# Staging of the third layer norm's rows in the full `xn` buffer, with chunked stores and a split, delayed statistics chain on GpSimd

A Trainium2 kernel in raw Bass, reviewed for correctness before it was run.

## The reference

~~~python
import numpy as np
import jax
import jax.numpy as jnp
def _softmax(x, axis=-1):
    return jax.nn.softmax(x, axis=axis)
def _gelu(x):
    return jax.nn.gelu(x, approximate=True)
def _silu(x):
    return jax.nn.silu(x)
def _sigmoid(x):
    return jax.nn.sigmoid(x)
def _layernorm(x, axis=-1, eps=1e-05):
    m = jnp.mean(x, axis=axis, keepdims=True)
    v = jnp.var(x, axis=axis, keepdims=True)
    return (x - m) / jnp.sqrt(v + eps)
def _scatter_add(tgt, idx, src, axis=0):
    return tgt.at[idx].add(src)
def _segment_sum(src, seg, n):
    return jax.ops.segment_sum(src, seg, n)
kernel_name = 'mk_macaron_d1_jaxref_r8_f735e7'
def setup_inputs(seed: int=0):
    np.random.seed(seed)
    _w = jnp.asarray
    def _L0_attn_setup():
        import jax, jax.numpy as jnp
        import numpy as np
        D_MODEL = 128
        N_HEADS = 16
        D_HEAD = D_MODEL // N_HEADS
        EPS = 1e-06
        B, N = (1, 256)
        def _phi(x):
            return jax.nn.elu(x) + 1.0
        def _split_heads(y, b, n):
            return y.reshape(b, n, N_HEADS, D_HEAD).transpose(0, 2, 1, 3)
        key = jax.random.key(seed)
        ks = jax.random.split(key, 10)
        s = 1.0 / np.sqrt(D_MODEL)
        return {'x': jax.random.normal(ks[0], (B, N, D_MODEL), dtype=jnp.float32), 'mask': jnp.tril(jnp.ones((N, N), dtype=bool)), 'Wq': jax.random.normal(ks[1], (D_MODEL, D_MODEL), dtype=jnp.float32) * s, 'bq': jax.random.normal(ks[2], (D_MODEL,), dtype=jnp.float32) * s, 'Wk': jax.random.normal(ks[3], (D_MODEL, D_MODEL), dtype=jnp.float32) * s, 'bk': jax.random.normal(ks[4], (D_MODEL,), dtype=jnp.float32) * s, 'Wv': jax.random.normal(ks[5], (D_MODEL, D_MODEL), dtype=jnp.float32) * s, 'bv': jax.random.normal(ks[6], (D_MODEL,), dtype=jnp.float32) * s, 'Wo': jax.random.normal(ks[7], (D_MODEL, D_MODEL), dtype=jnp.float32) * s, 'bo': jax.random.normal(ks[8], (D_MODEL,), dtype=jnp.float32) * s}
    _L0_attn_in = _L0_attn_setup()
    def _L0_ffn_setup():
        import jax, jax.numpy as jnp
        import numpy as np
        NUM_EXPERTS = 8
        TOP_K = 2
        B, S, D, DF = (4, 256, 128, 512)
        key = jax.random.key(seed)
        ks = jax.random.split(key, 5)
        scale_in = 1.0 / np.sqrt(D)
        scale_ff = 1.0 / np.sqrt(DF)
        return {'x': jax.random.normal(ks[0], (B, S, D), dtype=jnp.float32), 'Wg': jax.random.normal(ks[1], (D, NUM_EXPERTS), dtype=jnp.float32) * scale_in, 'W1': jax.random.normal(ks[2], (NUM_EXPERTS, D, DF), dtype=jnp.float32) * scale_in, 'b1': jnp.zeros((NUM_EXPERTS, DF), dtype=jnp.float32), 'W2': jax.random.normal(ks[3], (NUM_EXPERTS, DF, D), dtype=jnp.float32) * scale_ff, 'b2': jnp.zeros((NUM_EXPERTS, D), dtype=jnp.float32)}
    _L0_ffn_in = _L0_ffn_setup()
    _d = {'L0_attn_x': _L0_attn_in['x'], 'L0_attn_mask': _L0_attn_in['mask'], 'L0_attn_Wq': _L0_attn_in['Wq'], 'L0_attn_bq': _L0_attn_in['bq'], 'L0_attn_Wk': _L0_attn_in['Wk'], 'L0_attn_bk': _L0_attn_in['bk'], 'L0_attn_Wv': _L0_attn_in['Wv'], 'L0_attn_bv': _L0_attn_in['bv'], 'L0_attn_Wo': _L0_attn_in['Wo'], 'L0_attn_bo': _L0_attn_in['bo'], 'L0_ffn_Wg': _L0_ffn_in['Wg'], 'L0_ffn_W1': _L0_ffn_in['W1'], 'L0_ffn_b1': _L0_ffn_in['b1'], 'L0_ffn_W2': _L0_ffn_in['W2'], 'L0_ffn_b2': _L0_ffn_in['b2']}
    _x0 = _d['L0_attn_x']
    _d['L0_attn_x'] = jax.random.normal(jax.random.fold_in(jax.random.key(seed), 1), (1, 2048, 128), dtype=_x0.dtype)
    del _x0
    return _d
def reference(L0_attn_x, L0_attn_mask, L0_attn_Wq, L0_attn_bq, L0_attn_Wk, L0_attn_bk, L0_attn_Wv, L0_attn_bv, L0_attn_Wo, L0_attn_bo, L0_ffn_Wg, L0_ffn_W1, L0_ffn_b1, L0_ffn_W2, L0_ffn_b2):
    def _L0_attn_ref(x, mask, Wq, bq, Wk, bk, Wv, bv, Wo, bo):
        import jax, jax.numpy as jnp
        import numpy as np
        D_MODEL = 128
        N_HEADS = 16
        D_HEAD = D_MODEL // N_HEADS
        EPS = 1e-06
        B, N = (1, 256)
        def _phi(x):
            return jax.nn.elu(x) + 1.0
        def _split_heads(y, b, n):
            return y.reshape(b, n, N_HEADS, D_HEAD).transpose(0, 2, 1, 3)
        b, n, _ = x.shape
        q = _phi(_split_heads(x @ Wq.T + bq, b, n))
        k = _phi(_split_heads(x @ Wk.T + bk, b, n))
        v = _split_heads(x @ Wv.T + bv, b, n)
        kv = jnp.einsum('bhnd,bhne->bhnde', k, v)
        kv_prefix = jnp.cumsum(kv, axis=2)
        k_prefix = jnp.cumsum(k, axis=2)
        numer = jnp.einsum('bhnd,bhnde->bhne', q, kv_prefix)
        denom = jnp.einsum('bhnd,bhnd->bhn', q, k_prefix)[..., None]
        out_heads = numer / (denom + EPS)
        merged = out_heads.transpose(0, 2, 1, 3).reshape(b, n, D_MODEL)
        return merged @ Wo.T + bo
    def _L0_ffn_ref(x, Wg, W1, b1, W2, b2):
        import jax, jax.numpy as jnp
        import numpy as np
        NUM_EXPERTS = 8
        TOP_K = 2
        B, S, D, DF = (4, 256, 128, 512)
        gate_logits = jnp.einsum('bsd,de->bse', x, Wg)
        top_w, top_i = jax.lax.top_k(gate_logits, TOP_K)
        top_w = jax.nn.softmax(top_w.astype(jnp.float32), axis=-1).astype(x.dtype)
        onehot = jax.nn.one_hot(top_i, NUM_EXPERTS, dtype=x.dtype)
        w_per_expert = jnp.einsum('bske,bsk->bse', onehot, top_w)
        results = jnp.zeros_like(x)
        for i in range(NUM_EXPERTS):
            h = jax.nn.gelu(jnp.einsum('bsd,df->bsf', x, W1[i]) + b1[i])
            out_i = jnp.einsum('bsf,fd->bsd', h, W2[i]) + b2[i]
            results = results + w_per_expert[..., i:i + 1] * out_i
        return results
    x = L0_attn_x
    x = x + 0.5 * _L0_ffn_ref(_layernorm(x, axis=-1), L0_ffn_Wg, L0_ffn_W1, L0_ffn_b1, L0_ffn_W2, L0_ffn_b2)
    x = x + _L0_attn_ref(_layernorm(x, axis=-1), L0_attn_mask, L0_attn_Wq, L0_attn_bq, L0_attn_Wk, L0_attn_bk, L0_attn_Wv, L0_attn_bv, L0_attn_Wo, L0_attn_bo)
    x = x + 0.5 * _L0_ffn_ref(_layernorm(x, axis=-1), L0_ffn_Wg, L0_ffn_W1, L0_ffn_b1, L0_ffn_W2, L0_ffn_b2)
    return x
_drawn_inputs = setup_inputs
def setup_inputs(seed=0):
    import zlib
    import numpy as np
    out = dict(_drawn_inputs(seed))
    spreads = {'L0_ffn_b1': (0.0, 0.1), 'L0_ffn_b2': (0.0, 0.1)}
    factors = {'L0_attn_bq': 22.089, 'L0_attn_bk': 26.072, 'L0_attn_Wq': 3.116}
    for name, (base, spread) in spreads.items():
        noise = np.random.default_rng([zlib.crc32(name.encode()), seed]).standard_normal(out[name].shape)
        drawn = base * np.exp(spread * noise) if base else spread * noise
        out[name] = jnp.asarray(drawn.astype(out[name].dtype))
    for name, factor in factors.items():
        out[name] = (out[name] * factor).astype(out[name].dtype)
    return out
~~~

## The kernel before

This version passed the check below.

Parts that the change does not touch are left out, as marked.

~~~python
from contextlib import ExitStack
import concourse.bass as bass
from concourse import mybir
F32 = mybir.dt.float32
F32R = mybir.dt.float32r
BF16 = mybir.dt.bfloat16
I32 = mybir.dt.int32
U32 = mybir.dt.uint32
ALU = mybir.AluOpType
ACT = mybir.ActivationFunctionType
AX = mybir.AxisListType
P = 128
RING = 3
def at_least(eng, sem, value):
    if isinstance(value, int) and value <= 0:
        return
    eng.wait_ge(sem, value)
def macaron_kernel(nc, x_d, Wa, ba, Wg, W1b, W2, b2, out_d):
    T, D = x_d.shape[1], x_d.shape[2]
    E, DF = W2.shape[0], W2.shape[1]
    H, DH = 16, D // 16
    NT = T // P
    FC = DF // P
    TOPK = 2
    NS = (TOPK * T + E * (P - 1)) // P
    QD = 3 * D
    VE = DH + 1
    LN_EPS, ATT_EPS = 1e-5, 1e-6
    CH = 4
    WARM_COUNTS, WARM_HOTS, WARM_INVERSE, WARM_EXPERTS, WARM_ATTENTION, WARM_PROJECT = 8, 4, 4, 8, 9, 4
    NC = NT // CH
    KT = TOPK * NT
    HOTS = ((0, 8), (8, 16), (16, 20))
    ACT_Q, POOL_Q = 20, 30
    assert D == P and NS % RING == 0 and T & (T - 1) == 0
    with ExitStack() as ctx:
        def sb(name, shape, dt=F32):
            return ctx.enter_context(nc.sbuf_tensor(name, shape, dt))
        def sem(name):
            return ctx.enter_context(nc.semaphore(name))
        banks = ctx.enter_context(nc.psum_tensor("banks", [P, 8, 512], F32))
# ... lines 42 to 66 left out
        x = sb("x", [P, NT, P])
        xn = sb("xn", [P, NT, P])
        xnT = sb("xnT", [P, NT * P])
        stats = sb("stats", [P, NT, 6])
# ... lines 71 to 93 left out
        chosen = sb("chosen", [P, NT, E], BF16)
        more = sb("more", [P, E, NT])
        tiles_of = sb("tiles_of", [P, E])
        below = sb("below", [P, E, E])
        first_tile = sb("first_tile", [P, E])
        end_tile = sb("end_tile", [P, E])
        past = sb("past", [P, NS, E])
        expert_f = sb("expert_f", [P, NS])
        expert_w = sb("expert_w", [P, NS], I32)
        expert_i = sb("expert_i", [P, NS], I32)
        w_pair = sb("w_pair", [P, TOPK, NT, E])
        w_all = sb("w_all", [P, NT, E])
        w_allT = sb("w_allT", [P, P])
        slot = sb("slot", [P, NT, E])
        picked = sb("picked", [P, TOPK, NT, E])
        pos_i = sb("pos_i", [P, TOPK * NT], I32)
        hi_i = sb("hi_i", [P, TOPK * NT], I32)
        lo_i = sb("lo_i", [P, TOPK * NT], I32)
        hi_f = sb("hi_f", [P, TOPK * NT])
        lo_f = sb("lo_f", [P, TOPK * NT])
        off = sb("off", [P, POOL_Q - ACT_Q, P], BF16)
        warm = sb("warm", [P, 2, 3])
        lo_hot = sb("lo_hot", [P, TOPK * NT, P], BF16)
        hi_hot = sb("hi_hot", [P, TOPK * NT, NS], BF16)
        hi_val = sb("hi_val", [P, TOPK * NT, 2, NS], BF16)
        back = sb("back", [P, 2 * NS])
        row_f = sb("row_f", [P, NS])
        empty = sb("empty", [P, NS])
        dst_row = sb("dst_row", [P, NS], I32)
        src_row = sb("src_row", [P, NS], I32)
        top = sb("top", [P, TOPK, NT])
        gap = sb("gap", [P, NT])
        gap_exp = sb("gap_exp", [P, NT])
        gap_den = sb("gap_den", [P, NT])
        half_w = sb("half_w", [P, TOPK, NT])
        xg = sb("xg", [P, RING, P])
        xgT = sb("xgT", [P, RING, P])
        h_pre = sb("h_pre", [P, RING, DF])
        h_act = sb("h_act", [P, RING, DF])
        y_tile = sb("y_tile", [P, RING, P])
        y_back = sb("y_back", [P, TOPK, NT, P])
        xn_ring = sb("xn_ring", [P, 2, P])
        xa = sb("xa", [P, 2, P])
        xaT = sb("xaT", [P, 2, P])
        neg = sb("neg", [P, 2, 2 * P])
        expo = sb("expo", [P, 2, 2 * P])
        qk = sb("qk", [P, 2, 2 * P])
        vx = sb("vx", [P, 2, VE, H])
        qT = sb("qT", [P, 2, P])
        kv = sb("kv", [P, 2, DH, P])
        state = sb("state", [P, H * VE])
        prod = sb("prod", [P, VE * P])
        local = sb("local", [P, VE, H])
        nd = sb("nd", [P, VE, H])
        den = sb("den", [P, H])
        rden = sb("rden", [P, H])
        merged = sb("merged", [P, 2, P])
        mT = sb("mT", [P, 2, P])
        xn_rows = [nc.dram_tensor(f"xn_rows{f}", [T, D], F32).ap() for f in range(2)]
        y_rows = [nc.dram_tensor(f"y_rows{f}", [TOPK * T + NS * P, D], F32).ap() for f in range(2)]
        x_in = [sem(f"x_in{c}") for c in range(NC)]
        wg_in, w2_in, b2_in, attn_in = map(sem, ("wg_in", "w2_in", "b2_in", "attn_in"))
        w1b_in = [sem(f"w1b_in{r}") for r in range(RING)]
        experts_ready, expert_w_ready = sem("experts_ready"), sem("expert_w_ready")
        b2_blk_ready, w_all_ready, w_allT_ps, w_allT_sb = map(
            sem, ("b2_blk_ready", "w_all_ready", "w_allT_ps", "w_allT_sb"))
        b2_ps, b2_added, x_mid = sem("b2_ps"), sem("b2_added"), sem("x_mid")
        const_step, consts, blank_ready = sem("const_step"), sem("consts"), sem("blank_ready")
        center_ready, fold_ps, fold_sb, bo_added = map(sem, ("center_ready", "fold_ps", "fold_sb", "bo_added"))
        shift_step = sem("shift_step")
        dve_step = sem("dve_step")
        var_ready, std_ready, shift_ready = sem("var_ready"), sem("std_ready"), sem("shift_ready")
        xn_ready, xn_stored = sem("xn_ready"), sem("xn_stored")
        xnT_ps, xnT_sb, logits_ps = sem("xnT_ps"), sem("xnT_sb"), sem("logits_ps")
        chosen_ready, counts_ps, before_ps = sem("chosen_ready"), sem("counts_ps"), sem("before_ps")
        stats_ready = sem("stats_ready")
        att_var, att_rstd, ln3_root, ln3_step, ln3_ready = map(
            sem, ("att_var", "att_rstd", "ln3_root", "ln3_step", "ln3_ready"))
        hi_ready, pair_ready = sem("hi_ready"), sem("pair_ready")
        x_first, inter_ps = sem("x_first"), sem("inter_ps")
        hot_ready, back_ps, table_ready = sem("hot_ready"), sem("back_ps"), sem("table_ready")
        lo_ready, off_ready, act_hot_ready = sem("lo_ready"), sem("off_ready"), sem("act_hot_ready")
        gap_ready, gap_exp_ready = sem("gap_ready"), sem("gap_exp_ready")
# ... lines 177 to 179 left out
        y_ps, y_sb = map(sem, ("y_ps", "y_sb"))
        y_loaded = [[sem(f"y_loaded{k}_{c}") for c in range(NC)] for k in range(TOPK)]
        xa_sb, xa_ps, xaT_sb, qkv_ps = map(sem, ("xa_sb", "xa_ps", "xaT_sb", "qkv_ps"))
        neg_sb, exp_sb, v_sb, phi_sb = map(sem, ("neg_sb", "exp_sb", "v_sb", "phi_sb"))
# ... lines 184 to 194 left out
        PARTS = (((0, NT // 2), (NT // 2, NT)), ((0, NT - 2), (NT - 2, NT)))
        def logit_bank(f, k):
            bank, first = (((6, 0), (0, 0)), ((3, H * VE), (0, 0)))[f][k]
            return banks[:, bank, first:first + NT * E]
        def parts_done(f, k):
            return len(PARTS[0]) * f + k + 1
        before_bank = banks[:, 7, 0:NT * E]
        count_bank = banks[:, 1, 0:E]
        back_bank = banks[:, 0, 0:2 * NS]
        prefix_bank = banks[:, 0:3, 0:VE // 3 * P]
        qkv_bank = banks[:, 4, 0:QD]
        xa_bank, qT_bank, xn_bank = banks[:, 5, 0:P], banks[:, 5, P:2 * P], banks[:, 4, QD:QD + P]
        def xn_tail_bank(t): return banks[:, (1, 2, 4, 5)[t % 4], 0:P]
        inter_bank = banks[:, 3, 0:H * VE]
        proj_bank, m_bank = banks[:, 6, 0:P], banks[:, 6, P:2 * P]
        state_bank = banks[:, 7, 0:H * VE]
        def slots(eng, body):
            for r in range(RING):
                body(r, r)
            with eng.Fori(1, NS // RING - 1) as j:
                for r in range(RING):
                    body(j * RING + r, r)
            for r in range(RING):
                body(NS - RING + r, r)
        block = ctx.enter_context(nc.Block())
        @block.sync
        def _(sp):
            x_v = x_d[0].rearrange("(t p) d -> p t d", p=P)
            for c in range(NC):
                sp.dma_start(x[:, c * CH:(c + 1) * CH, :], x_v[:, c * CH:(c + 1) * CH, :]).then_inc(x_in[c], 16)
            sp.dma_start(wg[:, :], Wg).then_inc(wg_in, 16)
            sp.dma_start(w2[:, :].rearrange("p (e n) -> p e n", n=P),
                         W2.rearrange("e (c p) d -> p (e c) d", p=P)).then_inc(w2_in, 16)
            sp.dma_start(w_attn[:, :], Wa).then_inc(attn_in, 16)
            sp.dma_start(bias[:, :], ba).then_inc(attn_in, 16)
            for t in range(NT):
                sp.dma_start(b2_rep[t * E:(t + 1) * E, :], b2).then_inc(b2_in, 16)
            for f in range(2):
                if f == 0:
                    rows = xn_rows[0].rearrange("(t p) d -> p t d", p=P)
                    for c in range(NC):
                        sp.wait_ge(xn_ready, CH * (c + 1))
                        sp.dma_start(rows[:, c * CH:(c + 1) * CH, :], xn[:, c * CH:(c + 1) * CH, :]).then_inc(xn_stored, 16)
                else:
                    rows = xn_rows[1].rearrange("(t p) d -> t p d", p=P)
                    for t in range(NT):
                        sp.wait_ge(xn_ready, NT + t + 1)
                        sp.wait_ge(xn_stored, 16 * (NC + t))
                        sp.dma_start(rows[t], xn_ring[:, t % 2, :]).then_inc(xn_stored, 16)
                sp.wait_ge(experts_ready, f + 1)
                base = NS * f
                def stage(i, r):
                    e = sp.value_load(expert_i[0:1, bass.ds(i, 1)], min_val=0, max_val=E - 1)
                    at_least(sp, h_ps, base + i - RING + 1)
                    at_least(sp, h_biased, base + i - RING + 1)
                    sp.dma_start(w1b[:, r, :], W1b[bass.ds(e, 1), :, :].rearrange("a p n -> (a p) n")).then_inc(w1b_in[r], 16)
                slots(sp, stage)
                for r in range(RING):
                    sp.wait_ge(scattered[r], 16 * (NS // RING) * (f + 1))
                back_rows = y_rows[f][0:TOPK * T, :].rearrange("(k t p) d -> k p t d", k=TOPK, p=P)
                for c in range(NC):
                    for k in range(TOPK):
                        sp.dma_start(y_back[:, k, c * CH:(c + 1) * CH, :],
                                     back_rows[k, :, c * CH:(c + 1) * CH, :]).then_inc(y_loaded[k][c], 16)
            out_v = out_d[0].rearrange("(t p) d -> p t d", p=P)
            for c in range(NC):
                sp.wait_ge(x_final, CH * (c + 1))
                sp.dma_start(out_v[:, c * CH:(c + 1) * CH, :], x[:, c * CH:(c + 1) * CH, :]).then_inc(out_stored, 16)
            sp.wait_ge(out_stored, 16 * NC)
        @block.gpsimd
        def _(pool):
            g = nc.gpsimd
            g.memset(ident[:, :], 0.0).then_inc(const_step, 1)
            g.memset(tri[:, :], 1.0).then_inc(const_step, 1)
            g.memset(strict_bf[:, :], 1.0).then_inc(const_step, 1)
            g.memset(before[:, :, :], 1.0).then_inc(const_step, 1)
            g.memset(head_mask[:, :, :], 1.0).then_inc(const_step, 1)
            pool.wait_ge(const_step, 5)
            g.affine_select(out=ident[:, :], in_=ident[:, :], compare_op=ALU.not_equal, fill=1.0, base=0,
                            pattern=[[-1, P]], channel_multiplier=1).then_inc(consts, 1)
            g.memset(ones_bf[:, :], 1.0).then_inc(consts, 1)
            g.memset(per_feature[:, :], 1.0 / D).then_inc(consts, 1)
            g.affine_select(out=before[:, :, :], in_=before[:, :, :], compare_op=ALU.is_ge, fill=0.0, base=-1,
                            pattern=[[1, E], [-1, E]], channel_multiplier=0).then_inc(consts, 1)
            g.affine_select(out=strict_bf[:, :], in_=strict_bf[:, :], compare_op=ALU.is_ge, fill=0.0, base=-1,
                            pattern=[[1, P]], channel_multiplier=-1).then_inc(consts, 1)
            flt = dict(allow_small_or_imprecise_dtypes=True)
            g.iota(slot_no[:, :], pattern=[[1, NS]], base=0, channel_multiplier=0, **flt).then_inc(consts, 1)
            g.iota(lane_no[:, :], pattern=[[1, P]], base=0, channel_multiplier=0, **flt).then_inc(consts, 1)
            g.iota(full_tiles[:, :], pattern=[[P, NT]], base=0, channel_multiplier=0, **flt).then_inc(consts, 1)
            g.iota(pair_no[:, :], pattern=[[1, TOPK * NT]], base=1, channel_multiplier=0, **flt).then_inc(consts, 1)
            g.iota(own_lane[:, :], pattern=[[0, 1]], base=0, channel_multiplier=1, **flt).then_inc(consts, 1)
            g.affine_select(out=tri[:, :], in_=tri[:, :], compare_op=ALU.is_ge, fill=0.0, base=0,
                            pattern=[[1, P]], channel_multiplier=-1).then_inc(consts, 1)
            g.affine_select(out=head_mask[:, :, :], in_=head_mask[:, :, :], compare_op=ALU.is_ge, fill=0.0, base=0,
                            pattern=[[0, VE], [-DH, H]], channel_multiplier=1).then_inc(const_step, 1)
            pool.wait_ge(const_step, 6)
            g.affine_select(out=head_mask[:, :, :], in_=head_mask[:, :, :], compare_op=ALU.is_ge, fill=0.0,
                            base=DH - 1, pattern=[[0, VE], [DH, H]], channel_multiplier=-1).then_inc(consts, 1)
            g.memset(tile_mask[:, :], 1.0).then_inc(const_step, 1)
            pool.wait_ge(const_step, 7)
            g.affine_select(out=tile_mask[:, :], in_=tile_mask[:, :], compare_op=ALU.is_ge, fill=0.0, base=0,
                            pattern=[[-E, NT]], channel_multiplier=1).then_inc(const_step, 1)
            pool.wait_ge(const_step, 8)
            g.affine_select(out=tile_mask[:, :], in_=tile_mask[:, :], compare_op=ALU.is_ge, fill=0.0, base=E - 1,
                            pattern=[[E, NT]], channel_multiplier=-1).then_inc(const_step, 1)
            g.iota(spare_row[:, :], pattern=[[P, NS]], base=TOPK * T + P, channel_multiplier=1, **flt).then_inc(spare_ready, 1)
            g.memset(minus_half[:, :], -0.5).then_inc(const_step, 1)
            g.memset(halves_scale[:, :, 0], -0.5).then_inc(const_step, 1)
            g.memset(halves_scale[:, :, 1], 1.0 / D).then_inc(const_step, 1)
            g.memset(quarter[:, :], 0.25).then_inc(const_step, 1)
            g.memset(eps[:, :], LN_EPS).then_inc(const_step, 1)
            g.memset(center[:, :], -1.0 / D).then_inc(const_step, 1)
            pool.wait_ge(const_step, 15)
            g.affine_select(out=center[:, :], in_=center[:, :], compare_op=ALU.not_equal, fill=1.0 - 1.0 / D, base=0,
                            pattern=[[-1, P]], channel_multiplier=1).then_inc(center_ready, 1)
            g.memset(vx[:, :, :, :], 1.0).then_inc(consts, 1)
            g.memset(state[:, :], 0.0).then_inc(consts, 1)
            pool.wait_ge(b2_in, 16 * NT)
            g.tensor_tensor(b2_blk[:, :, :], b2_rep[:, :].unsqueeze(1).to_broadcast([P, NT, P]),
                            tile_mask[:, :].unsqueeze(2).to_broadcast([P, NT, P]), ALU.mult).then_inc(b2_blk_ready, 1)
            def ffn_moves(f):
                for a in range(0, KT, KT // 4):
                    pool.wait_ge(hi_ready, 2 * f + 2 * a // KT + 1)
                    b = a + KT // 4
                    g.tensor_tensor(hi_val[:, a:b, 1, :], hi_hot[:, a:b, :],
                                    pair_no[:, a:b].unsqueeze(2).to_broadcast([P, KT // 4, NS]), ALU.mult).then_inc(pair_ready, 1)
                for q in range(POOL_Q, KT):
                    g.tensor_scalar(lo_hot[:, q, :], lane_no[:, :], lo_f[:, q:q + 1], None,
                                    ALU.is_equal).then_inc(pair_ready, 1)
                pool.wait_ge(xn_stored, 16 * (NC + NT * f))
                pool.wait_ge(table_ready, f + 1)
                lag = 7
                for n in range(NS + lag):
                    if n < NS:
                        at_least(pool, xg_ps, NS * f + n - RING + 1)
                        g.indirect_dma_start(
                            out=xg[:, n % RING, :], out_offset=None, in_=xn_rows[f][:, :],
                            in_offset=bass.IndirectOffsetOnAxis(ap=src_row[:, n:n + 1], axis=0),
                        ).then_inc(gathered[n % RING], 16)
                    i = n - lag
                    if i >= 0:
                        pool.wait_ge(y_sb, NS * f + i + 1)
                        g.indirect_dma_start(
                            out=y_rows[f][:, :],
                            out_offset=bass.IndirectOffsetOnAxis(ap=dst_row[:, i:i + 1], axis=0),
                            in_=y_tile[:, i % RING, :], in_offset=None,
                        ).then_inc(scattered[i % RING], 16)
            def reciprocal_root(k, a, b):
                pool.wait_ge(att_var, k + 1)
                g.tensor_tensor(rstd[:, a:b], var[:, a:b], minus_half[:, a:b], ALU.pow).then_inc(att_rstd, 1)
            ffn_moves(0)
            reciprocal_root(0, 0, CH)
            def outer(i):
                r = i % 2
                pool.wait_ge(phi_sb, i + 1)
                pool.wait_ge(v_sb, i + 1)
                at_least(pool, prefix_ps, i - 1)
                k4 = qk[:, r, P:2 * P].rearrange("p (h d) -> p h d", h=H).unsqueeze(1).to_broadcast([P, DH, H, DH])
                v4 = vx[:, r, 0:DH, :].unsqueeze(3).to_broadcast([P, DH, H, DH])
                o4 = kv[:, r, :, :].rearrange("p e (h d) -> p e h d", h=H)
                g.tensor_tensor(o4, k4, v4, ALU.mult).then_inc(kv_sb, 1)
            def ln3_moments(b):
                t = b * CH
                pool.wait_ge(stats_ready, NT + t + CH)
                at_least(pool, ln3_ready, b)
                st = stats[:, t:t + CH, :]
                g.tensor_tensor(halves_3[:, :, :], st[:, :, 1:3], st[:, :, 4:6], ALU.add).then_inc(ln3_step, 1)
                g.tensor_tensor(apart_3[:, :], st[:, :, 1], st[:, :, 4], ALU.subtract).then_inc(ln3_step, 1)
                pool.wait_ge(ln3_step, b * 7 + 2)
                g.tensor_tensor(halves_3[:, :, :], halves_3[:, :, :], halves_scale[:, :, :], ALU.mult).then_inc(ln3_step, 1)
                g.tensor_tensor(apart_quarter_3[:, :], apart_3[:, :], quarter[:, :], ALU.mult).then_inc(ln3_step, 1)
                pool.wait_ge(ln3_step, b * 7 + 4)
                g.tensor_tensor(apart_3[:, :], apart_3[:, :], apart_quarter_3[:, :], ALU.mult).then_inc(ln3_step, 1)
                g.tensor_tensor(var_3[:, :], halves_3[:, :, 1], eps[:, :], ALU.add).then_inc(ln3_step, 1)
                pool.wait_ge(ln3_step, b * 7 + 6)
                g.tensor_tensor(var_3[:, :], var_3[:, :], apart_3[:, :], ALU.add).then_inc(ln3_step, 1)
                pool.wait_ge(ln3_step, b * 7 + 7)
                g.tensor_tensor(rstd_3[:, t:t + CH], var_3[:, :], minus_half[:, 0:CH], ALU.pow).then_inc(ln3_root, 1)
                pool.wait_ge(ln3_root, b + 1)
                g.tensor_tensor(shift_3[:, t:t + CH], halves_3[:, :, 0], rstd_3[:, t:t + CH], ALU.mult).then_inc(ln3_ready, 1)
            def add_bo(j):
                pool.wait_ge(xa_sb, 2 * j + 2)
                x2 = x[:, 2 * j:2 * j + 2, :]
                g.tensor_tensor(x2, x2, w_fold[:, QD:].unsqueeze(1).to_broadcast([P, 2, P]), ALU.add).then_inc(bo_added, 1)
            for i in range(NT):
                outer(i)
                if i == 0:
                    reciprocal_root(1, CH, NT)
                    pool.wait_ge(fold_sb, 2)
                if i % 2 == 0:
                    add_bo(i // 2)
                if i >= CH + 2 and i % CH == 2:
                    ln3_moments(i // CH - 1)
            ln3_moments(NC - 1)
            ffn_moves(1)
        @block.scalar
        def _(act):
            s = nc.scalar
            def ffn(f):
                if f == 0:
                    for half in range(2):
                        act.wait_ge(var_ready, half + 1)
                        cols = slice(half * NT // 2, (half + 1) * NT // 2)
                        s.activation(std[:, cols], var[:, cols], ACT.Sqrt).then_inc(std_ready, 1)
                        for c in range(half * NC // 2, (half + 1) * NC // 2):
                            act.wait_ge(xnT_ps, c + 1)
                            s.copy(xnT[:, c * CH * P:(c + 1) * CH * P], xnT_bank(c)).then_inc(xnT_sb, 1)
                if f == 0:
                    act.wait_ge(fold_ps, 1)
                    s.copy(wg_mid[:, :], banks[:, 1, 0:E]).then_inc(fold_sb, 1)
                    s.copy(w_fold[:, :], banks[:, 7, :]).then_inc(fold_sb, 1)
                act.wait_ge(lo_ready, f + 1)
                for q in range(ACT_Q, POOL_Q):
                    ins = s.activation(off[:, q - ACT_Q, :], lane_no[:, :], ACT.Square, scale=-1.0,
                                       bias=lo_f[:, q:q + 1])
                ins.then_inc(off_ready, 1)
                act.wait_ge(off_ready, f + 1)
                s.activation(lo_hot[:, ACT_Q:POOL_Q, :], off[:, :, :], ACT.Relu, scale=-1.0,
                             bias=tri[:, P - 1:P]).then_inc(act_hot_ready, 1)
                s.activation(warm[:, f, 0:1], tri[:, 0:1], ACT.Exp)
                act.wait_ge(gap_ready, f + 1)
                s.activation(gap_exp[:, :], gap[:, :], ACT.Exp).then_inc(gap_exp_ready, 1)
                s.activation(warm[:, f, 1:2], tri[:, 0:1], ACT.Gelu_apprx_tanh)
                base = NS * f
                def rows(i, r):
                    act.wait_ge(xg_ps, base + i + 1)
                    at_least(act, h_ps, base + i - RING + 1)
                    s.copy(xgT[:, r, :], xg_bank).then_inc(xg_sb, 1)
                def step(i, r, lead=True):
                    if lead:
                        rows(i + 2, (r + 2) % RING)
                    act.wait_ge(h_biased, base + i + 1)
                    at_least(act, y_ps, base + i - RING + 1)
                    s.activation(h_act[:, r, :], h_pre[:, r, :], ACT.Gelu_apprx_tanh).then_inc(h_gelu, 1)
                rows(0, 0)
                rows(1, 1)
                for r in range(RING):
                    step(r, r)
                with act.Fori(1, NS // RING - 1) as j:
                    for r in range(RING):
                        step(j * RING + r, r)
                for r in range(RING):
                    step(NS - RING + r, r, lead=(r + 2 < RING))
                if f == 0:
                    s.activation(warm[:, f, 2:3], tri[:, 0:1], ACT.Exp)
                act.wait_ge(w_allT_ps, f + 1)
                s.copy(w_allT[:, :], w_allT_bank).then_inc(w_allT_sb, 1)
            ffn(0)
            def norm_3(t):
                act.wait_ge(ln3_ready, t // CH + 1)
                if t >= 2:
                    act.wait_ge(xn_stored, 16 * (NC + t - 1))
                s.activation(xn_ring[:, t % 2, :], x[:, t, :], ACT.Identity,
                             bias=shift_3[:, t:t + 1], scale=rstd_3[:, t:t + 1]).then_inc(xn_ready, 1)
            def turned_3(t, bank):
                act.wait_ge(xnT_ps, NC + t + 1)
                s.copy(xnT[:, (t % 2) * P:(t % 2 + 1) * P], bank).then_inc(xnT_sb, 1)
            def norm(i):
                if i == CH:
                    act.wait_ge(shift_ready, 2)
                at_least(act, xa_ps, i - 1)
                s.activation(xa[:, i % 2, :], x[:, i, :], ACT.Identity,
                             bias=shift[:, i:i + 1], scale=rstd[:, i:i + 1]).then_inc(xa_sb, 1)
            def pre(i):
                r = i % 2
                act.wait_ge(xa_ps, i + 1)
                at_least(act, qkv_ps, i - 1)
                s.copy(xaT[:, r, :], xa_bank).then_inc(xaT_sb, 1)
                act.wait_ge(qkv_ps, i + 1)
                at_least(act, exp_sb, i - 1)
                s.activation(neg[:, r, :], qkv_bank[:, 0:2 * P], ACT.Relu, scale=-1.0).then_inc(neg_sb, 1)
                at_least(act, kv_sb, i - 1)
                at_least(act, state_ps, i - 1)
                s.copy(vx[:, r, 0:DH, :], qkv_bank[:, 2 * P:QD].rearrange("p (h d) -> p d h", h=H)).then_inc(v_sb, 1)
                if i >= 4:
                    turned_3(i - 4, xn_bank)
                act.wait_ge(neg_sb, i + 1)
                at_least(act, phi_sb, i - 1)
                s.activation(expo[:, r, :], neg[:, r, :], ACT.Exp, scale=-1.0).then_inc(exp_sb, 1)
            def post(i):
                act.wait_ge(m_ps, i + 1)
                at_least(act, proj_ps, i - 1)
                s.copy(mT[:, i % 2, :], m_bank).then_inc(mT_sb, 1)
            act.wait_ge(consts, 14)
            act.wait_ge(shift_ready, 1)
            norm(0)
            norm(1)
            pre(0)
            pre(1)
            norm(2)
            NORM_LAG = 2 * CH
            for i in range(NT):
                act.wait_ge(qT_ps, i + 1)
                at_least(act, inter_ps, i - 1)
                s.copy(qT[:, i % 2, :], qT_bank).then_inc(qT_sb, 1)
                if i:
                    post(i - 1)
                if i + 2 < NT:
                    pre(i + 2)
                else:
                    turned_3(i - 2, xn_bank)
                if i + 3 < NT:
                    norm(i + 3)
                if i >= NORM_LAG:
                    norm_3(i - NORM_LAG)
            post(NT - 1)
            for t in range(NT - 2, NT):
                turned_3(t, xn_tail_bank(t))
            for t in range(NT - NORM_LAG, NT):
                norm_3(t)
            ffn(1)
        @block.vector
        def _(dve):
            v = nc.vector
            steps = [0]
            def link(ins):
                steps[0] += 1
                ins.then_inc(dve_step, 1)
                dve.wait_ge(dve_step, steps[0])
            def variance(a, b, done):
                me, mo = stats[:, a:b, 1], stats[:, a:b, 4]
                v.tensor_tensor(m_sum[:, a:b], me, mo, ALU.add).then_inc(dve_step, 1)
                v.tensor_tensor(v_sum[:, a:b], stats[:, a:b, 2], stats[:, a:b, 5], ALU.add).then_inc(dve_step, 1)
                steps[0] += 2
                link(v.tensor_tensor(m_dif[:, a:b], me, mo, ALU.subtract))
                v.tensor_scalar(mean[:, a:b], m_sum[:, a:b], 0.5, None, ALU.mult).then_inc(dve_step, 1)
                steps[0] += 1
                link(v.scalar_tensor_tensor(out=v_dif[:, a:b], in0=m_dif[:, a:b], scalar=0.25, in1=m_dif[:, a:b],
                                            op0=ALU.mult, op1=ALU.mult))
                link(v.scalar_tensor_tensor(out=v_dif[:, a:b], in0=v_sum[:, a:b], scalar=1.0 / D, in1=v_dif[:, a:b],
                                            op0=ALU.mult, op1=ALU.add))
                v.tensor_scalar(var[:, a:b], v_dif[:, a:b], LN_EPS, None, ALU.add).then_inc(done, 1)
# ... lines 528 to 533 left out
            def gate_and_route(f):
                if f == 0:
                    dve.wait_ge(consts, 14)
                for k, (a, b) in enumerate(PARTS[f]):
# ... lines 538 to 547 left out
                    steps[0] += 2 * E - 1
                    if f == 1 and k == 0:
                        residual(NT - 1)
                        moments(NT - 1)
# ... lines 552 to 615 left out
                else:
                    link(v.tensor_tensor(gap[:, :], top[:, 1, :], top[:, 0, :], ALU.subtract))
                    dve.wait_ge(ln3_ready, NC)
                    v.tensor_tensor(gap[:, :], gap[:, :], rstd_3[:, :], ALU.mult).then_inc(gap_ready, 1)
                dve.wait_ge(gap_exp_ready, f + 1)
# ... lines 621 to 626 left out
            def experts(f):
# ... lines 628 to 640 left out
                LAG = 2
# ... lines 642 to 658 left out
            def combine(f):
                for c in range(NC):
                    dve.wait_ge(b2_ps, NC * f + c + 1)
                    xc = x[:, c * CH:(c + 1) * CH, :].rearrange("p t d -> p (t d)")
                    v.tensor_tensor(xc, banks[:, 2 + c, :], xc, ALU.add).then_inc(b2_added, 1)
                for t in range(NT):
                    if t % CH == 0:
                        dve.wait_ge(y_loaded[0][t // CH], 16 * (f + 1))
                        dve.wait_ge(b2_added, NC * f + t // CH + 1)
                        for u in range(t, t + CH):
                            v.scalar_tensor_tensor(out=x[:, u, :], in0=y_back[:, 0, u, :],
# ... lines 670 to 673 left out
                    v.scalar_tensor_tensor(out=x[:, t, :], in0=y_back[:, 1, t, :],
                                           scalar=half_w[:, 1, t:t + 1], in1=x[:, t, :],
                                           op0=ALU.mult, op1=ALU.add).then_inc(x_final if f else x_mid, 1)
                    if f == 0 and t:
                        dve.wait_ge(x_mid, t)
                        v.bn_stats(stats[:, t - 1, :], x[:, t - 1, :]).then_inc(stats_ready, 1)
                        if t == CH:
                            dve.wait_ge(stats_ready, CH)
                            variance(0, CH, att_var)
                    if f == 0 and t == NT - 3:
                        phi(0)
                    if f == 0 and t == 2 * CH - 2:
                        attention_shift(0, 0, CH)
                if f == 0:
# ... lines 688 to 692 left out
            def start_half(half):
# ... lines 694 to 703 left out
                for t in range(a, b):
                    v.tensor_scalar(xn[:, t, :], x[:, t, :], mean[:, t:t + 1], rstd[:, t:t + 1],
                                    ALU.subtract, ALU.mult).then_inc(xn_ready, 1)
            start_half(0)
            start_half(1)
# ... lines 709 to 758 left out
        def _(pe):
# ... lines 760 to 765 left out
            def gate():
                def turn(c):
                    for t in range(c * CH, (c + 1) * CH):
                        pe.wait_ge(xn_ready, t + 1)
                        last = pe.transpose(xnT_bank(c)[:, (t % CH) * P:(t % CH + 1) * P], xn[:, t, :], ident[:, :])
                    last.then_inc(xnT_ps, 1)
                def logits(c):
# ... lines 773 to 779 left out
                pe.wait_ge(wg_in, 16)
                for c in range(0, NC, 2):
                    turn(c)
                    turn(c + 1)
# ... lines 784 to 824 left out
            def experts(f):
# ... lines 826 to 856 left out
                def step(j, r, last=False):
                    i = j * RING + r
                    if not (last and r + 2 >= RING):
                        transposed_rows(j, r, 2)
                    if not (last and r + 1 >= RING):
                        hidden(j, r, 1)
                    if not (isinstance(i, int) and i == 0):
                        output(i - 1, (r - 1) % RING)
                transposed_rows(0, 0, 0)
# ... lines 866 to 880 left out
                pe.wait_ge(y_sb, NS * (f + 1))
                for c in range(NC):
                    last = mm(banks[:, 2 + c, :], w_allT[:, :],
                              b2_blk[:, c * CH:(c + 1) * CH, :].rearrange("p t n -> p (t n)"), start=True, stop=True)
# ... lines 885 to 889 left out
            def turn_3(t, bank):
                pe.wait_ge(x_attn, t + 1)
                at_least(pe, xnT_sb, NC + t)
                pe.transpose(bank, x[:, t, :], ident[:, :]).then_inc(xnT_ps, 1)
            def gate_3(t, part=0, done=False):
                pe.wait_ge(xnT_sb, NC + t + 1)
                last = mm(logit_bank(1, part)[:, t * E:(t + 1) * E], xnT[:, (t % 2) * P:(t % 2 + 1) * P], wg_mid[:, :],
                          start=True, stop=True)
# ... lines 898 to 972 left out
_INS = ['L0_attn_x', 'W_attn', 'b_attn', 'L0_ffn_Wg', 'W1b', 'L0_ffn_W2', 'L0_ffn_b2']
def kernel(**inputs):
# ... lines 975 to 980 left out
    E, D, DF = W1.shape
# ... lines 982 to 985 left out
    for name in _INS:
        a = _np.ascontiguousarray(inputs[name])
        arrays[f"in_{name}"] = a
        args.append(nc.dram_tensor(f"in_{name}", a.shape, _mybir.dt.from_np(a.dtype), kind="ExternalInput").ap())
    shape = inputs['L0_attn_x'].shape
    out = nc.dram_tensor("out_0", shape, _mybir.dt.float32, kind="ExternalOutput").ap()
# ... lines 992 to 995 left out
~~~

## The change

The third layer norm used a two-tile ring, so each normalised tile from the third on had to wait for an earlier store to finish. The change writes all sixteen tiles into `xn`, idle after the first expert pass, and stores them in four chunks of four tiles as the first pass does. It also splits the GpSimd statistics into `ln3_moments` and `ln3_roots`, issued two tiles apart between the attention outer products. ScalarE's `norm_3` runs three tiles later to match, so neither engine should stall.

~~~diff
--- before.py
+++ after.py
@@ -131,9 +131,8 @@
         h_pre = sb("h_pre", [P, RING, DF])
         h_act = sb("h_act", [P, RING, DF])
         y_tile = sb("y_tile", [P, RING, P])
         y_back = sb("y_back", [P, TOPK, NT, P])
-        xn_ring = sb("xn_ring", [P, 2, P])
         xa = sb("xa", [P, 2, P])
         xaT = sb("xaT", [P, 2, P])
         neg = sb("neg", [P, 2, 2 * P])
         expo = sb("expo", [P, 2, 2 * P])
@@ -235,13 +234,12 @@
                     for c in range(NC):
                         sp.wait_ge(xn_ready, CH * (c + 1))
                         sp.dma_start(rows[:, c * CH:(c + 1) * CH, :], xn[:, c * CH:(c + 1) * CH, :]).then_inc(xn_stored, 16)
                 else:
-                    rows = xn_rows[1].rearrange("(t p) d -> t p d", p=P)
-                    for t in range(NT):
-                        sp.wait_ge(xn_ready, NT + t + 1)
-                        sp.wait_ge(xn_stored, 16 * (NC + t))
-                        sp.dma_start(rows[t], xn_ring[:, t % 2, :]).then_inc(xn_stored, 16)
+                    rows = xn_rows[1].rearrange("(t p) d -> p t d", p=P)
+                    for c in range(NC):
+                        sp.wait_ge(xn_ready, NT + CH * (c + 1))
+                        sp.dma_start(rows[:, c * CH:(c + 1) * CH, :], xn[:, c * CH:(c + 1) * CH, :]).then_inc(xn_stored, 16)
                 sp.wait_ge(experts_ready, f + 1)
                 base = NS * f
                 def stage(i, r):
                     e = sp.value_load(expert_i[0:1, bass.ds(i, 1)], min_val=0, max_val=E - 1)
@@ -321,9 +319,9 @@
                                     pair_no[:, a:b].unsqueeze(2).to_broadcast([P, KT // 4, NS]), ALU.mult).then_inc(pair_ready, 1)
                 for q in range(POOL_Q, KT):
                     g.tensor_scalar(lo_hot[:, q, :], lane_no[:, :], lo_f[:, q:q + 1], None,
                                     ALU.is_equal).then_inc(pair_ready, 1)
-                pool.wait_ge(xn_stored, 16 * (NC + NT * f))
+                pool.wait_ge(xn_stored, 16 * NC * (f + 1))
                 pool.wait_ge(table_ready, f + 1)
                 lag = 7
                 for n in range(NS + lag):
                     if n < NS:
@@ -356,9 +354,8 @@
                 g.tensor_tensor(o4, k4, v4, ALU.mult).then_inc(kv_sb, 1)
             def ln3_moments(b):
                 t = b * CH
                 pool.wait_ge(stats_ready, NT + t + CH)
-                at_least(pool, ln3_ready, b)
                 st = stats[:, t:t + CH, :]
                 g.tensor_tensor(halves_3[:, :, :], st[:, :, 1:3], st[:, :, 4:6], ALU.add).then_inc(ln3_step, 1)
                 g.tensor_tensor(apart_3[:, :], st[:, :, 1], st[:, :, 4], ALU.subtract).then_inc(ln3_step, 1)
                 pool.wait_ge(ln3_step, b * 7 + 2)
@@ -368,8 +365,10 @@
                 g.tensor_tensor(apart_3[:, :], apart_3[:, :], apart_quarter_3[:, :], ALU.mult).then_inc(ln3_step, 1)
                 g.tensor_tensor(var_3[:, :], halves_3[:, :, 1], eps[:, :], ALU.add).then_inc(ln3_step, 1)
                 pool.wait_ge(ln3_step, b * 7 + 6)
                 g.tensor_tensor(var_3[:, :], var_3[:, :], apart_3[:, :], ALU.add).then_inc(ln3_step, 1)
+            def ln3_roots(b):
+                t = b * CH
                 pool.wait_ge(ln3_step, b * 7 + 7)
                 g.tensor_tensor(rstd_3[:, t:t + CH], var_3[:, :], minus_half[:, 0:CH], ALU.pow).then_inc(ln3_root, 1)
                 pool.wait_ge(ln3_root, b + 1)
                 g.tensor_tensor(shift_3[:, t:t + CH], halves_3[:, :, 0], rstd_3[:, t:t + CH], ALU.mult).then_inc(ln3_ready, 1)
@@ -383,11 +382,15 @@
                     reciprocal_root(1, CH, NT)
                     pool.wait_ge(fold_sb, 2)
                 if i % 2 == 0:
                     add_bo(i // 2)
-                if i >= CH + 2 and i % CH == 2:
+                if i > CH and i % CH == 3:
                     ln3_moments(i // CH - 1)
+                if i > 2 * CH and i % CH == 1:
+                    ln3_roots(i // CH - 2)
+            ln3_roots(NC - 2)
             ln3_moments(NC - 1)
+            ln3_roots(NC - 1)
             ffn_moves(1)
         @block.scalar
         def _(act):
             s = nc.scalar
@@ -442,11 +445,9 @@
                 s.copy(w_allT[:, :], w_allT_bank).then_inc(w_allT_sb, 1)
             ffn(0)
             def norm_3(t):
                 act.wait_ge(ln3_ready, t // CH + 1)
-                if t >= 2:
-                    act.wait_ge(xn_stored, 16 * (NC + t - 1))
-                s.activation(xn_ring[:, t % 2, :], x[:, t, :], ACT.Identity,
+                s.activation(xn[:, t, :], x[:, t, :], ACT.Identity,
                              bias=shift_3[:, t:t + 1], scale=rstd_3[:, t:t + 1]).then_inc(xn_ready, 1)
             def turned_3(t, bank):
                 act.wait_ge(xnT_ps, NC + t + 1)
                 s.copy(xnT[:, (t % 2) * P:(t % 2 + 1) * P], bank).then_inc(xnT_sb, 1)
@@ -482,9 +483,9 @@
             norm(1)
             pre(0)
             pre(1)
             norm(2)
-            NORM_LAG = 2 * CH
+            NORM_LAG = 2 * CH + 3
             for i in range(NT):
                 act.wait_ge(qT_ps, i + 1)
                 at_least(act, inter_ps, i - 1)
                 s.copy(qT[:, i % 2, :], qT_bank).then_inc(qT_sb, 1)
~~~

## The check

The check is the build for the chip, then a run in the instruction-level simulator with its race detector on. The run must end, and the outputs must be finite and agree with the reference within bounds. The ways it can end:

A. it passes
B. a data race: two accesses to the same memory (SBUF, PSUM or DRAM) that nothing orders, a PSUM bank conflict among them
C. a semaphore race: a wait that different increments can meet, or an increment or clear that is not ordered with a wait and can change what the wait sees
D. deadlock or hang: instructions wait on each other for ever, whether the build finds the cycle, the simulator stops, or the run times out
E. NaN or inf turns up in an output or on the way
F. wrong values: finite, but they differ from the reference by more than the check allows
G. a read of memory that was never written or still holds another tile's data, or an access out of bounds
H. the build refuses the kernel: no space, an operand or instruction that the hardware rules do not allow, or a check of the builder such as low-precision accumulation
I. the chip stops the program with an error

## The review, before the run

The sizes are NT = 16, CH = 4, NC = 4 and NS = 39.

**Reuse of `xn`.** The new writer is ScalarE's `norm_3`. Three earlier accesses must be finished.
- VectorE's writes in `start_half` reach TensorE through `xn_ready`.
- TensorE's transposes reach ScalarE directly. `ffn(0)` waits `act.wait_ge(xnT_ps, c + 1)` for all four chunks.
- The first pass's stores are closed by GpSimd's `pool.wait_ge(xn_stored, 16 * NC * (f + 1))`, which is 64 at f = 0. GpSimd raises `ln3_ready` only after that, and `norm_3` waits on `ln3_ready`. The chain is complete.

In the second pass each tile is written once, so no store competes with a rewrite. Chunk c covers tiles 4c to 4c+3, and SP waits for `NT + CH * (c + 1)`. Safe.

**`xn_stored`.** Four DMAs add 64 in each pass. The visible waits are 64 and 128, each the full total so far. Second-pass stores need `xn_ready` above 16, which needs `ln3_ready`, which follows the first wait in GpSimd's program. They therefore cannot help satisfy 64. No intermediate count is waited on.

**DRAM layout.** The `p t d` view places tile t, lane p at row 128t + p, as the old per-tile store did. The gather waits for 128. Safe.

**Order of the moments and roots.**
- `ln3_moments` runs at i = 7, 11 and 15 for b = 0, 1 and 2.
- `ln3_roots` runs at i = 9 and 13 for b = 0 and 1.
- After the loop come roots 2, moments 3 and roots 3.

The sequence strictly alternates m0 r0 m1 r1 m2 r2 m3 r3, so the single-buffered `halves_3` and `var_3` never hold two blocks at once. Each `ln3_moments` makes seven `ln3_step` increments, and waits of 7b+2, +4, +6 and +7 match. `ln3_root` and `ln3_ready` each reach 4.

**The removed `at_least(pool, ln3_ready, b)`.** This place deserves the least trust. `var_3` and `apart_3` are still protected by `ln3_root` and `ln3_step`. `halves_3` is not: the `shift_3` multiply of block b−1 reads it, and the first add of block b overwrites it. No remaining visible semaphore wait covers that pair. The tightest case is r2 directly before m3, where only the `stats_ready` wait intervenes and does not imply the multiply finished.

Both instructions are on GpSimd over the same partitions. By the Trainium skill's GPSIMD page, each core owns its 16 partitions and starts the next instruction only after finishing its share of the last. The read therefore precedes the write per core. This is write after read, not the read-after-write case for which the code keeps its waits. It fails only if the detector demands a semaphore for this case too.

**Deadlock.**
- `norm_3(0)` now runs at ScalarE trip 11 and needs r0 from GpSimd trip 9. In that trip `post(10)` already needs attention output that depends on `outer(10)`, which GpSimd issues after r0.
- `norm_3(4)` at trip 15 needs r1 from trip 13, the same two-trip distance as before.
- m0 at trip 7 needs `moments(3)`, m1 at trip 11 needs `moments(7)`, and m2 at trip 15 needs `moments(11)`. Each wait is one trip later than in the old schedule.
- m3 needs `moments(15)`, which follows part 0's logits for tiles 0 to 13. ScalarE supplies those in `turned_3(13)` before `norm_3(4)`.
- The tail calls `norm_3(5)` to `norm_3(15)` in order, sixteen increments in all. `ffn_moves(1)` still follows r3.

**Remaining items.** `rstd_3` and `shift_3` have separate columns per block and are read by the other engines after `ln3_ready`. `xn` has the same shape and dtype in both passes, and every tile is written before its store. SBUF use falls by the removed ring. The arithmetic is unchanged. An omitted reader of `xn` or `xn_ring` is possible, but nothing shown points to one.

Chances: A 0.70, B 0.19, C 0.03, D 0.03, E 0.01, F 0.02, G 0.01, H 0.01, I 0.00.
Forecast: A.

## The result

The version failed with a data race.

~~~text
RaceCondition: Single-core race (core 0)
WRITE(halves_3) without proper synchronization with prior op READ(halves_3) which is Pool instruction #147, but this WRITE is only synchronized with Pool instructions through #146.
Prior Instruction I-899 :  PL TensorTensor wait:S[ln3_root]>=1 out=[dt.float32@shift_3_set:[[16, 128], [1, 4]]] in=[dt.float32@halves_3_set:[[8, 128], [2, 4]], dt.float32@rstd_3_set:[[16, 128], [1, 4]]] op=AluOpType.mult  update:S[ln3_ready]++1
Current Instruction I-911 :  PL TensorTensor wait:S[stats_ready]>=24 out=[dt.float32@halves_3_set:[[8, 128], [1, 8]]] in=[dt.float32@stats_set+25:[[96, 128], [6, 4], [1, 2]], dt.float32@stats_set+28:[[96, 128], [6, 4], [1, 2]]] op=AluOpType.add  update:S[ln3_step]++1
~~~

## The repair

A later version passed the same check. Against the failing version:

~~~diff
--- before.py
+++ after.py
@@ -349,18 +349,19 @@
                 pool.wait_ge(v_sb, i + 1)
                 at_least(pool, prefix_ps, i - 1)
                 k4 = qk[:, r, P:2 * P].rearrange("p (h d) -> p h d", h=H).unsqueeze(1).to_broadcast([P, DH, H, DH])
                 v4 = vx[:, r, 0:DH, :].unsqueeze(3).to_broadcast([P, DH, H, DH])
                 o4 = kv[:, r, :, :].rearrange("p e (h d) -> p e h d", h=H)
                 g.tensor_tensor(o4, k4, v4, ALU.mult).then_inc(kv_sb, 1)
             def ln3_moments(b):
                 t = b * CH
                 pool.wait_ge(stats_ready, NT + t + CH)
+                at_least(pool, ln3_ready, b)
                 st = stats[:, t:t + CH, :]
                 g.tensor_tensor(halves_3[:, :, :], st[:, :, 1:3], st[:, :, 4:6], ALU.add).then_inc(ln3_step, 1)
                 g.tensor_tensor(apart_3[:, :], st[:, :, 1], st[:, :, 4], ALU.subtract).then_inc(ln3_step, 1)
                 pool.wait_ge(ln3_step, b * 7 + 2)
                 g.tensor_tensor(halves_3[:, :, :], halves_3[:, :, :], halves_scale[:, :, :], ALU.mult).then_inc(ln3_step, 1)
                 g.tensor_tensor(apart_quarter_3[:, :], apart_3[:, :], quarter[:, :], ALU.mult).then_inc(ln3_step, 1)
                 pool.wait_ge(ln3_step, b * 7 + 4)
                 g.tensor_tensor(apart_3[:, :], apart_3[:, :], apart_quarter_3[:, :], ALU.mult).then_inc(ln3_step, 1)
                 g.tensor_tensor(var_3[:, :], halves_3[:, :, 1], eps[:, :], ALU.add).then_inc(ln3_step, 1)
~~~

## Why

The fault is the deletion of `at_least(pool, ln3_ready, b)` from `ln3_moments`. That wait was the only line shown that ordered two GpSimd accesses to the single-buffered `halves_3`.
- **The read:** `ln3_roots` reads the buffer last, in `g.tensor_tensor(shift_3[:, t:t + CH], halves_3[:, :, 0], rstd_3[:, t:t + CH], ALU.mult).then_inc(ln3_ready, 1)`.
- **The write:** the next `ln3_moments` overwrites it first, in `g.tensor_tensor(halves_3[:, :, :], st[:, :, 1:3], st[:, :, 4:6], ALU.add)`.

The tool's numbers name the blocks. The prior instruction waits on `ln3_root` at 1, and `pool.wait_ge(ln3_root, b + 1)` gives 1 for b = 0. The current instruction waits on `stats_ready` at 24. `NT + t + CH` is 16 + 4 + 4 = 24 for b = 1.

By the loop conditions, `ln3_roots(0)` is called at i = 9 (9 > 8, 9 % 4 = 1). `ln3_moments(1)` is called at i = 11 (11 > 4, 11 % 4 = 3). Between them GpSimd issues `outer(10)`, `add_bo(5)` and `outer(11)`.

None of their waits is on `ln3_ready`, and nothing shown makes them imply that the multiply completed. The `stats_ready` wait concerns VectorE's statistics and does not imply it either. GpSimd's last proof about itself is the multiply's own wait on `ln3_root`, which the `pow` just before it raises. This fits the report: the write is ordered after Pool instructions through #146, and the read is #147. That #146 is the `pow` is an inference.

Program order on GpSimd is therefore not enough for this detector, even for a write after a read and with other instructions in between. The other buffers of the chain keep their edges. The `pow`, which reads `var_3`, is covered by the `ln3_root` wait. The add that reads `apart_3` is covered by `ln3_step` at `b * 7 + 7`. Only the multiply, the last instruction of a block, signals through `ln3_ready` alone.

The repair puts back the one deleted line. At b = 1 it waits for `ln3_ready` at 1, which the multiply of block 0 raises. At b = 2 and 3 it waits for 2 and 3. Each increment comes from a `ln3_roots` call earlier in GpSimd's own order, so the wait cannot block for ever. At b = 0 `at_least` returns at once.

The line orders the write after the read's completion, which is a real edge. By the skill's GPSIMD page each core may already keep that order, so on the chip it may add nothing; the check requires it.

The repair leaves everything else alone and passes. So the rest of the change is not the cause: staging in `xn`, four chunked stores, the `xn_stored` totals, the split into moments and roots, and `NORM_LAG = 2 * CH + 3`.

The evidence does not settle whether the failing version would compute wrong values, since the output shown is this one report and no values. It also does not show whether blocks 2 and 3 would have been reported, though their code has the same gap.

## On a chip

Probably only the checker objects. The Trainium skill's GPSIMD page says each core serves its own 16 partitions and begins the next instruction once its share of the last is finished, and both accesses cover the same 128 partitions, so each core should read before it overwrites. No run on a chip is shown.

## The review in hindsight

The review found the cause: it named the removed wait, the buffer `halves_3`, the multiply and the first add, and called this the place of least trust. It then chose A, with B at 0.19.

The step that went wrong is "This is write after read, not the read-after-write case for which the code keeps its waits." The visible code contradicts it. The deleted wait served a write after a read on GpSimd itself, since `ln3_ready` is raised by GpSimd's own multiply.

ScalarE does the same in `pre`. `at_least(act, exp_sb, i - 1)` waits on ScalarE's own Exp, which read `neg[:, r, :]`, before the Relu overwrites that slot. A kernel that passed was paying for such waits.

The review applied a statement about the chip to a check that is a race detector, and left "It fails only if the detector demands a semaphore for this case too" open. The pair it called tightest, block 2 to block 3, has the same gap in the code. The report came earlier, at block 0 to block 1, so three `tensor_tensor` instructions between the read and the write did not prevent it.

Its treatment of `xn`, `xn_stored`, the counts and deadlock agrees with the repaired version's pass.

## What to carry to other kernels

When a change deletes a wait, list every pair that the wait ordered, write after read on the same engine included, and find another wait or an explicit drain that orders each pair. In this check, program order on GpSimd did not count as synchronisation, even with three instructions between read and overwrite. For a single buffer, check that the completion of each reader, the last one in the chain included, is ordered before the next round writes, by a wait, directly or through other waits, or by an explicit drain that orders the pair. That the chip may keep the order does not close a race the detector looks for.
